# A change to a kernel

A Trainium2 kernel in raw Bass. Each change is traced through the code before it is run; then its result is given, and at the end why.

## The inputs

From the reference program:

~~~python
kernel_name = 'mk_xattn_seq_d4_seqx_r8_398f2a'
~~~

The reference program's inputs, by name, type and shape:

~~~text
x: float32 [16, 128, 256]
ctx_2048: float32 [16, 128, 256]
mask_1x1xSxS2_fc1: float32 [1, 1, 128, 128]
mask_Bx1xSxS2_ff1: float32 [16, 1, 128, 128]
L0_xattn_ln1_s: float32 [256]
L0_xattn_ln1_b: float32 [256]
L0_xattn_w_qkv: float32 [256, 768]
L0_xattn_b_qkv: float32 [768]
L0_xattn_w_ao: float32 [256, 256]
L0_xattn_b_ao: float32 [256]
L0_xattn_ln2_s: float32 [256]
L0_xattn_ln2_b: float32 [256]
L0_xattn_w_q: float32 [256, 256]
L0_xattn_b_q: float32 [256]
L0_xattn_w_kv: float32 [256, 512]
L0_xattn_b_kv: float32 [512]
L0_xattn_w_co: float32 [256, 256]
L0_xattn_b_co: float32 [256]
L0_xattn_ln3_s: float32 [256]
L0_xattn_ln3_b: float32 [256]
L0_xattn_w1: float32 [256, 1024]
L0_xattn_b1: float32 [1024]
L0_xattn_w2: float32 [1024, 256]
L0_xattn_b2: float32 [256]
L1_xattn_ln1_scale: float32 [256]
L1_xattn_ln1_offset: float32 [256]
L1_xattn_wq1: float32 [256, 2048]
L1_xattn_bq1: float32 [2048]
L1_xattn_wk1: float32 [256, 2048]
L1_xattn_bk1: float32 [2048]
L1_xattn_wv1: float32 [256, 2048]
L1_xattn_bv1: float32 [2048]
L1_xattn_wo1: float32 [2048, 256]
L1_xattn_bo1: float32 [256]
L1_xattn_bias_k1: float32 [1, 1, 16, 128]
L1_xattn_bias_v1: float32 [1, 1, 16, 128]
L1_xattn_ln2_scale: float32 [256]
L1_xattn_ln2_offset: float32 [256]
L1_xattn_wq2: float32 [256, 2048]
L1_xattn_bq2: float32 [2048]
L1_xattn_wk2: float32 [256, 2048]
L1_xattn_bk2: float32 [2048]
L1_xattn_wv2: float32 [256, 2048]
L1_xattn_bv2: float32 [2048]
L1_xattn_wo2: float32 [2048, 256]
L1_xattn_bo2: float32 [256]
L1_xattn_bias_k2: float32 [1, 1, 16, 128]
L1_xattn_bias_v2: float32 [1, 1, 16, 128]
L1_xattn_ln_mlp_scale: float32 [256]
L1_xattn_ln_mlp_offset: float32 [256]
L1_xattn_w_fc1: float32 [256, 1024]
L1_xattn_b_fc1: float32 [1024]
L1_xattn_w_fc2: float32 [1024, 256]
L1_xattn_b_fc2: float32 [256]
L2_xattn_w_q: float32 [256, 256]
L2_xattn_w_k: float32 [256, 256]
L2_xattn_w_v: float32 [256, 256]
L2_xattn_w_o: float32 [256, 256]
L2_xattn_alpha: float32 []
L3_xattn_ln1_w: float32 [256]
L3_xattn_ln1_b: float32 [256]
L3_xattn_ln2_w: float32 [256]
L3_xattn_ln2_b: float32 [256]
L3_xattn_maa_x: float32 [256]
L3_xattn_maa_w1: float32 [256, 160]
L3_xattn_maa_w2: float32 [5, 32, 256]
L3_xattn_maa_stack: float32 [1, 5, 256]
L3_xattn_time_decay: float32 [256]
L3_xattn_td_w1: float32 [256, 64]
L3_xattn_td_w2: float32 [64, 256]
L3_xattn_u: float32 [32, 8, 1]
L3_xattn_Wr: float32 [256, 256]
L3_xattn_Wk: float32 [256, 256]
L3_xattn_Wv: float32 [256, 256]
L3_xattn_Wg: float32 [256, 256]
L3_xattn_Wo: float32 [256, 256]
L3_xattn_gn_w: float32 [256]
L3_xattn_gn_b: float32 [256]
L3_xattn_ffn_maa_k: float32 [256]
L3_xattn_ffn_maa_r: float32 [256]
L3_xattn_Wfk: float32 [256, 256]
L3_xattn_Wfr: float32 [256, 256]
L3_xattn_Wfv: float32 [256, 256]
~~~

## The kernel

This version passes the check below. Parts that the changes do not touch are left out, as marked.

~~~python
from contextlib import ExitStack
import numpy as np
import concourse.bass as bass
from concourse import mybir
ALU = mybir.AluOpType
ACT = mybir.ActivationFunctionType
F32 = mybir.dt.float32
F32R = mybir.dt.float32r
AX_X = mybir.AxisListType.X
P = 128
NB = 16
D = 256
# ... lines 13 to 37 left out
COLUMN_AT, at = {}, 0
# ... lines 39 to 73 left out
def wait(eng, sem, value):
    if isinstance(value, int) and value <= 0:
        return
    eng.wait_ge(sem, value)
# ... lines 78 to 120 left out
        self.banks = ctx.enter_context(nc.psum_tensor("banks", [P, 8, 512], F32))
        self.bank = [self.banks[:, i, :] for i in range(8)]
    def col(self, name, k=0, n=1):
        at = COLUMN_AT[name] + k
# ... lines 125 to 135 left out
        _, _, at, rows, cols = next(w for w in WEIGHTS[stage] if w[0] == name)
# ... lines 137 to 143 left out
        for name, dram, at, rows, cols in WEIGHTS.get(stage, []):
# ... lines 145 to 165 left out
        for of in [stage] + LOADED_IN.get(stage, []):
# ... lines 167 to 171 left out
        self.core, self.free = core, [list(r) for r in FREE[stage]]
# ... lines 173 to 181 left out
        before = [r[0] for r in self.free]
        self(name, shape)
        return self.core.place_r(name, next(b for b, r in zip(before, self.free) if r[0] != b), shape)
    def split(self, name, shape):
        before = [r[0] for r in self.free]
        full = self(name, shape)
        at = next(b for b, r in zip(before, self.free) if r[0] != b)
        before = [r[0] for r in self.free]
# ... lines 190 to 203 left out
        self.core, self.nc, self.prefix, self.all = core, core.nc, prefix, []
# ... lines 205 to 221 left out
def new_rows(core, dve, step, stat, p, update, update_ready, bias=None):
# ... lines 223 to 247 left out
def wide_attention(core, stage, n):
# ... lines 249 to 256 left out
    with ExitStack() as ctx:
# ... lines 258 to 284 left out
        bank = core.bank
# ... lines 286 to 371 left out
        def _(pe):
# ... lines 373 to 400 left out
            def project_v(p, g, u):
                if isinstance(p, int) and p == 0:
                    pe.wait_ge(w_ok[g], 3)
                for b in (1, 0):
# ... lines 405 to 407 left out
                    elif b == 0 and g == 0:
# ... lines 409 to 473 left out
            def body(p):
                last = isinstance(p, int) and p == NP - 1
                for g in range(NHG):
# ... lines 477 to 481 left out
                    elif g == 0:
# ... lines 483 to 571 left out
        def _(dve):
# ... lines 573 to 616 left out
            def residual(p):
                new_rows(core, dve, res_ok, stat, p, OUT[:, :].rearrange("p (b d) -> p b d", b=PAIR), out_ok)
            def body(p):
                first = isinstance(p, int) and p == 0
                last = isinstance(p, int) and p == NP - 1
                for g in range(NHG):
# ... lines 623 to 639 left out
                    if g == 0 and not first:
                        residual(p - 1)
# ... lines 642 to 664 left out
            residual(NP - 1)
def narrow_attentions(core):
# ... lines 667 to 679 left out
    with ExitStack() as ctx:
# ... lines 681 to 704 left out
        bank = core.bank
# ... lines 706 to 1028 left out
        def _(dve):
# ... lines 1030 to 1069 left out
            def residual(p):
                dve.wait_ge(out_ok, p + 1)
                dve.wait_ge(x_row_ok, p + 1)
                dve.tensor_tensor(core.x[:, rows_of(p), :], x_row[:, :, :], MISC[:, :].rearrange("p (b d) -> p b d", b=PAIR),
                                  ALU.add).then_inc(added, 1)
# ... lines 1075 to 1101 left out
            def slot(n, r, even):
# ... lines 1103 to 1106 left out
                if not even and r > 0:
                    residual(r - 1)
# ... lines 1109 to 1143 left out
            residual(NR - 1)
# ... lines 1145 to 1159 left out
        bank = core.bank
# ... lines 1161 to 1294 left out
def single_attention(core, stage):
    nc = core.nc
    SCALE = float(D) ** -0.5
    with ExitStack() as ctx:
# ... lines 1299 to 1309 left out
        bank = core.bank
        XT, Q, V, S, T, OUT, QK, VO = bank
# ... lines 1312 to 1448 left out
        def _(dve):
# ... lines 1450 to 1469 left out
            def residual(p):
                dve.wait_ge(out_ready, p + 1)
                dve.scalar_tensor_tensor(core.x[:, pair_of(p), :], halves(OUT), alpha[:, 0:1], core.x[:, pair_of(p), :],
                                         ALU.mult, ALU.add).then_inc(added, 1)
# ... lines 1474 to 1485 left out
            core.wait_loaded(dve, stage, "alpha")
            for p in range(NP):
                row_max(p)
                if p > 0:
                    residual(p - 1)
                if p + 1 < NP:
                    copy_q(p + 1)
                scale_probs(p)
                if p > 0:
                    statistics(p - 1)
                if p + 2 < NP:
                    rows_lo(p + 2)
            residual(NP - 1)
            statistics(NP - 1)
def recurrence(core, stage):
    nc = core.nc
    J = 8
    JJ = 2
    NT = J // JJ
    ROWS_OF = P // NT
    HT = P // J
    F = 5
    FK, FW, FV, FR, FG = range(F)
    R = 32
    RD = 64
    UNITS = KC * PAIR
    pre = "L3_xattn_"
    with ExitStack() as ctx:
        sb = Space(core, stage)
        sem = Signals(core, ctx, "r_")
        maa_w1, maa_w2, maa_w2g, td_w1, td_w2 = (core.weight(stage, n) for n in ("maa_w1", "maa_w2", "maa_w2g", "td_w1", "td_w2"))
        w = {n: core.weight(stage, n) for n in ("Wk", "Wv", "Wr", "Wg", "Wo", "Wfk", "Wfr", "Wfv")}
        state0 = core.weight(stage, "state0").rearrange("p (k b j) -> p k b j", k=KC, b=NB)
        pick = sb("pick", [P, JJ, P])
        head_sum = sb("head_sum", [P, JJ, JJ, HT])
        bonus_w = sb("bonus_w", [P, KC, P])
        mean_w = sb("mean_w", [P, P])
        centre_w = sb("centre_w", [P, P])
        gn_half = sb("gn_half", [P, 2 * KC])
        xn = sb("xn", [P, PAIR, D])
        xa = sb("xa", [P, KC, PAIR, P + 1])
        sx = sb("sx", [P, KC, PAIR, P])
        xmaa = sb("xmaa", [P, KC, PAIR, P])
        low, low_g = sb("low", [P, PT]), sb("low_g", [R, PT])
        mixed = sb("mixed", [P, F, KC, PT])
        td_low = sb("td_low", [RD, PT])
        kT, vT, rT = (sb(n, [P, 2, KC, PT]) for n in ("kT", "vT", "rT"))
        rk = sb("rk", [P, KC, PT])
        bonus = sb("bonus", [P, 2, KC, PT])
        rate = sb("rate", [P, 2, KC, PT])
        g_tanh = sb("g_tanh", [P, KC, PT])
        gate = sb("gate", [P, 2, KC, PT])
        decay = sb("decay", [P, 2, J, P + 1])
        kv = sb("kv", [P, 2, J, P + 1])
        states = sb("states", [P, J, P + 1])
        prod = sb("prod", [P, 2, J, P])
        raw = sb("raw", [P, UNITS * P])
        square = sb("square", [P, UNITS * P])
        log_var = sb("log_var", [P, UNITS * P])
        grstd = sb("grstd", [P, UNITS * P])
        unit_var = sb("unit_var", [P, KC, PT])
        affine = sb("affine", [P, KC, PT])
        zT = sb("zT", [P, KC, PT])
        log2, rstd2, shift2 = (sb(n, [P, PAIR]) for n in ("log2", "rstd2", "shift2"))
        shift1 = sb("shift1", [P, NB])
        xn2 = sb("xn2", [P, PAIR, D])
        xc = sb("xc", [P, KC, PAIR, P + 1])
        sx2 = sb("sx2", [P, KC, PAIR, P])
        xk2, xr2 = sb("xk2", [P, KC, PT]), sb("xr2", [P, KC, PT])
        relu, kkT = sb("relu", [P, KC, PT]), sb("kkT", [P, KC, PT])
        r_tanh = sb("r_tanh", [P, PAIR, D])
        r_gate = sb("r_gate", [P, PAIR, D])
        gated = sb("gated", [P, PAIR, D])
        bank = core.bank
# ... lines 1560 to 1566 stand in the diff
        read = {n: sem(n + "_read") for n in TILES}
        f_ready, f_read = sem("f_ready"), sem("f_read")
        xn_ok, first_ok, shift_ok, xmaa_ok, mix_ok = sem("xn_ok"), sem("first_ok"), sem("shift_ok"), sem("xmaa_ok"), sem("mix_ok")
        v_spread, kv_ok, decay_ok, scan_ok, prod_ok, summed = (sem(n) for n in ("v_spread", "kv_ok", "decay_ok", "scan_ok", "prod_ok", "summed"))
        rk_ok, raw_ok, centred, square_ok, grstd_ok, unit_ok, affine_ok, z_ok = (
            sem(n) for n in ("rk_ok", "raw_ok", "centred", "square_ok", "grstd_ok", "unit_ok", "affine_ok", "z_ok"))
        st_ok, mv2_ok, log2_ok, rstd2_ok, xn2_ok, c_first = (sem(n) for n in ("st_ok", "mv2_ok", "log2_ok", "rstd2_ok", "xn2_ok", "c_first"))
        sx2_ok, xk_ok, relu_ok, r_tanh_ok, result_ok, stored = (sem(n) for n in ("sx2_ok", "xk_ok", "relu_ok", "r_tanh_ok", "result_ok", "stored"))
        g_tanh_ok, shift1_ok, shift2_ok = sem("g_tanh_ok"), sem("shift1_ok"), sem("shift2_ok")
        block = ctx.enter_context(nc.Block())
        ctx_rows = core.cT[:, :, :].rearrange("p k (b t) -> p k b t", b=NB)
        def exists(p):
            return 0 <= p < NP
        def slots(slot):
            for p in range(-1, NP + 2):
                slot(p)
        parity = lambda p: p % 2
        flat = lambda t: t.rearrange("p k b t -> p k (b t)")
        halves = lambda t: t[:, :].rearrange("p (k t) -> p k t", k=KC)
        of_unit = lambda s: (s // PAIR, s % PAIR)
        tokens = lambda b: slice(b * P, (b + 1) * P)
        pair_of = lambda p: slice(p * PAIR, (p + 1) * PAIR)
        @block.sync
        def _(sp):
            core.load(sp, stage)
            for c in range(NP):
                sp.wait_ge(result_ok, c + 1)
                sp.dma_start(core.out[pair_of(c), :, :].rearrange("b t d -> t b d"), core.x[:, pair_of(c), :]).then_inc(stored, DMA)
            sp.wait_ge(stored, NP * DMA)
        @block.gpsimd
        def _(gp):
            gp.memset(pick[:, :, :], 0.0).then_inc(made, 1)
            gp.memset(head_sum[:, :, :, :], 0.0).then_inc(made, 1)
            gp.memset(decay[:, :, :, :], 0.0).then_inc(made, 1)
            gp.wait_ge(made, 3)
            for a in range(NT):
                rows = pick[a * ROWS_OF:(a + 1) * ROWS_OF, :, :].rearrange("p j (h i) -> p j h i", i=J)
                gp.affine_select(out=rows, in_=rows, compare_op=ALU.not_equal, fill=1.0, base=0,
                                 pattern=[[-HT, JJ], [-1, HT], [0, J]], channel_multiplier=1).then_inc(made, 1)
            gp.wait_ge(made, 7)
            for j in range(JJ):
                gp.memset(head_sum[:, j, j, :], 1.0).then_inc(made, 1)
            gp.wait_ge(made, 9)
            for j in range(JJ):
                gp.affine_select(out=head_sum[:, j, j, :], in_=head_sum[:, j, j, :], compare_op=ALU.is_ge, fill=0.0,
                                 base=0, pattern=[[-J, HT]], channel_multiplier=1).then_inc(made, 1)
            gp.wait_ge(made, 11)
            for j in range(JJ):
                gp.affine_select(out=head_sum[:, j, j, :], in_=head_sum[:, j, j, :], compare_op=ALU.is_ge, fill=0.0,
                                 base=J - 1, pattern=[[J, HT]], channel_multiplier=-1).then_inc(made, 1)
            gp.wait_ge(made, 13)
            def add_xa(a, fs):
                for f in fs:
                    gp.wait_ge(f_read, a * F + (f + 1))
                    to = mixed[:, f, :, :].rearrange("p k (b t) -> p k b t", b=PAIR)
                    gp.tensor_tensor(to, to, xa[:, :, :, 1:P + 1], ALU.add).then_inc(mix_ok, 1)
            def finish(c):
                gp.wait_ge(read["ff"], c + 1)
                gp.tensor_tensor(core.x[:, pair_of(c), :], gated[:, :, :], core.x[:, pair_of(c), :], ALU.add).then_inc(result_ok, 1)
            def matrices():
                same_head = lambda t: t.rearrange("p (n h) -> p n h", h=HT)
                for k in range(KC):
                    gp.memset(bonus_w[:, k, :], 1.0).then_inc(made, 1)
                gp.memset(mean_w[:, :], 0.0).then_inc(made, 1)
                gp.wait_ge(made, 16)
                for k in range(KC):
                    gp.affine_select(out=same_head(bonus_w[:, k, :]), in_=same_head(bonus_w[:, k, :]), compare_op=ALU.is_ge, fill=0.0,
                                     base=0, pattern=[[0, J], [-J, HT]], channel_multiplier=1).then_inc(made, 1)
                gp.wait_ge(made, 18)
                for k in range(KC):
                    gp.affine_select(out=same_head(bonus_w[:, k, :]), in_=same_head(bonus_w[:, k, :]), compare_op=ALU.is_ge, fill=0.0,
                                     base=J - 1, pattern=[[0, J], [J, HT]], channel_multiplier=-1).then_inc(made, 1)
                gp.wait_ge(made, 20)
                for k in range(KC):
                    gp.tensor_scalar(bonus_w[:, k, :], bonus_w[:, k, :], core.col(pre + "u", k), None, ALU.mult).then_inc(made, 1)
                for n in range(J):
                    gp.wait_ge(made, 22 + n)
                    gp.affine_select(out=same_head(mean_w[:, :]), in_=same_head(mean_w[:, :]), compare_op=ALU.not_equal, fill=1.0 / J,
                                     base=-n * HT, pattern=[[0, J], [-1, HT]], channel_multiplier=1).then_inc(made, 1)
                gp.wait_ge(made, 30)
                gp.tensor_tensor(centre_w[:, :], core.ident[:, :], mean_w[:, :], ALU.subtract).then_inc(made, 1)
            def slot(p):
                if exists(p + 1):
                    add_xa(p + 1, range(0, F))
                if exists(p - 2):
                    finish(p - 2)
            matrices()
            slots(slot)
        @block.tensor
        def _(pe):
            def spread_v(p, k):
                pe.wait_ge(read["v"], p + 1)
                wait(pe, kv_ok, p * UNITS + k * PAIR)
                for j in range(JJ):
                    for a in range(NT):
                        rows = slice(a * ROWS_OF, (a + 1) * ROWS_OF)
                        mm = pe.matmul(bank[a][:, j * PT:(j + 1) * PT], pick[rows, j, :], vT[rows, parity(p), k, :], start=True, stop=True)
                mm.then_inc(v_spread, 1)
            def sum_heads(p, s):
                n = p * UNITS + s
                pe.wait_ge(prod_ok, n + 1)
                if s == 0:
                    wait(pe, unit_ok, p)
                for j in range(JJ):
                    for a in range(NT):
                        mm = pe.matmul(OG[a * ROWS_OF:(a + 1) * ROWS_OF, s * P:(s + 1) * P], head_sum[:, j, :, :].rearrange("p e h -> p (e h)"),
                                       prod[:, n % 2, a * JJ + j, :], start=(j == 0), stop=(j == JJ - 1))
                mm.then_inc(summed, 1)
            def transposes(to, src):
                for k in range(KC):
                    for b in range(PAIR):
                        mm = pe.transpose(to[:, k * PT + b * P:k * PT + (b + 1) * P], src[:, b, k * P:(k + 1) * P], core.ident[:, :])
                return mm
            def feature_major(to, weight, moving):
                for t in range(KC):
                    for k in range(KC):
                        mm = pe.matmul(to[:, t * PT:(t + 1) * PT], weight[:, k, t * P:(t + 1) * P], moving[:, k, :], start=(k == 0), stop=(k == KC - 1))
                return mm
            def token_major(to, source, weight):
                for b in range(PAIR):
                    for k in range(KC):
                        mm = pe.matmul(to[:, b * D:(b + 1) * D], source[:, k, b * P:(b + 1) * P], weight[:, k, :], start=(k == 0), stop=(k == KC - 1))
                return mm
            def a_transpose(a):
                pe.wait_ge(xn_ok, a * PAIR + PAIR)
                wait(pe, read["r"], a)
                wait(pe, read["xc"], a - 3)
                transposes(Y, xn).then_inc(ready["xa"], 1)
            def a_low(a):
                pe.wait_ge(xmaa_ok, a * KC + KC)
                for m0, m1 in ((0, P), (P, F * R)):
                    at = 0 if m0 == 0 else PT
                    for k in range(KC):
                        mm = pe.matmul(Y[0:m1 - m0, at:at + PT], maa_w1[:, k, m0:m1], flat(xmaa[:, :, :, :])[:, k, :], start=(k == 0), stop=(k == KC - 1))
                mm.then_inc(ready["low"], 1)
            def a_mix(a, fs):
                pe.wait_ge(read["low"], a + 1)
# ... lines 1704 to 1713 stand in the diff
                        mm = pe.matmul(MIX[f][:, k * PT:(k + 1) * PT], src[r0:r0 + R, k * P:(k + 1) * P], rhs[r0:r0 + R, :], start=True, stop=True)
# ... lines 1715 to 1727 stand in the diff
                pe.wait_ge(f_read, a * F + F)
                feature_major(Y, w["Wv"], mixed[:, FV, :, :]).then_inc(ready["v"], 1)
            def project_rate(a):
                pe.wait_ge(read["k"], a + 1)
                pe.wait_ge(read["td"], a + 1)
                for t in range(KC):
                    mm = pe.matmul(X[:, t * PT:(t + 1) * PT], td_w2[:, t * P:(t + 1) * P], td_low[:, :], start=True, stop=True)
                mm.then_inc(ready["rate"], 1)
            def project_r(a):
                pe.wait_ge(mix_ok, a * F + FR + 1)
                pe.wait_ge(read["v"], a + 1)
                feature_major(Y, w["Wr"], mixed[:, FR, :, :]).then_inc(ready["r"], 1)
            def project_g(a):
                pe.wait_ge(read["rate"], a + 1)
                pe.wait_ge(mix_ok, a * F + FG + 1)
                feature_major(X, w["Wg"], mixed[:, FG, :, :]).then_inc(ready["g"], 1)
            def bonus_sums(a):
                pe.wait_ge(rk_ok, a + 1)
                pe.wait_ge(read["g"], a + 1)
                wait(pe, read["rr"], a - 2)
                for k in range(KC):
                    mm = pe.matmul(X[:, k * PT:(k + 1) * PT], bonus_w[:, k, :], rk[:, k, :], start=True, stop=True)
                mm.then_inc(ready["c"], 1)
            def centre(p):
                pe.wait_ge(raw_ok, p + 1)
                pe.wait_ge(read["c"], p + 1)
                pe.matmul(OG[:, :], centre_w[:, :], raw[:, :], start=True, stop=False)
                pe.matmul(OG[:, :], centre_w[:, :], bonus[:, parity(p), :, :].rearrange("p k t -> p (k t)"), start=False, stop=True).then_inc(centred, 1)
            def variance(p):
                pe.wait_ge(square_ok, p + 1)
                wait(pe, read["td"], min(p + 2, NP))
                wait(pe, read["ff"], p - 1)
                pe.matmul(Z[:, :], mean_w[:, :], square[:, :], start=True, stop=True).then_inc(ready["var"], 1)
            def project_out(c):
                pe.wait_ge(z_ok, c + 1)
                pe.wait_ge(read["td"], min(c + 3, NP))
                if c == NP - 1:
                    pe.wait_ge(read["kk"], c)
                token_major(Z, zT, w["Wo"]).then_inc(ready["out"], 1)
            def c_transpose(c):
                pe.wait_ge(xn2_ok, c * PAIR + PAIR)
                pe.wait_ge(read["r"], min(c + 4, NP))
                wait(pe, read["xc"], c)
                transposes(Y, xn2).then_inc(ready["xc"], 1)
            def project_kk(c):
                pe.wait_ge(xk_ok, c * (2 * KC) + KC)
                if c == NP - 2:
                    pe.wait_ge(read["var"], NP)
                else:
                    pe.wait_ge(read["out"], min(c + 2, NP))
                if c == NP - 1:
                    pe.wait_ge(read["ff"], c)
                feature_major(Z, w["Wfk"], xk2).then_inc(ready["kk"], 1)
            def project_rr(c):
                pe.wait_ge(xk_ok, c * (2 * KC) + 2 * KC)
                pe.wait_ge(read["g"], min(c + 4, NP))
                pe.wait_ge(read["c"], min(c + 3, NP))
                wait(pe, read["rr"], c)
                token_major(X, xr2, w["Wfr"]).then_inc(ready["rr"], 1)
            def project_ff(c):
                pe.wait_ge(read["kk"], c + 1)
                if c == NP - 2:
                    pe.wait_ge(read["out"], NP)
                token_major(Z, kkT, w["Wfv"]).then_inc(ready["ff"], 1)
            def slot(p):
                u, a, c, d = exists(p), exists(p + 1), exists(p - 1), exists(p - 2)
                if a:
                    if p + 1 == 0:
                        a_mix(0, (0, 1))
                    a_mix(p + 1, range(2, F))
                    if p + 1 == 0:
                        core.wait_loaded(pe, stage, "td_w1", "td_w2", "Wk", "Wv", "Wr", "Wg")
                    low_rate(p + 1)
                    project_k(p + 1)
# ... lines 1802 to 1850 left out
        def _(act):
# ... lines 1852 to 1862 left out
            def copy_xa(a):
                wait(act, mix_ok, a * F)
                act.activation(xa[:, :, :, 0:1], ctx_rows[:, :, pair_of(a), 1:2], ACT.Copy).then_inc(first_ok, 1)
                act.wait_ge(ready["xa"], a + 1)
                for k in range(KC):
                    done = act.activation(xa[:, k, :, 1:P + 1], halves(Y)[:, k, :].rearrange("p (b t) -> p b t", b=PAIR), ACT.Identity,
                                          scale=core.col(pre + "ln1_w", k), bias=core.col(pre + "ln1_b", k))
                done.then_inc(read["xa"], 1)
            def tanh_low(a):
                act.wait_ge(ready["low"], a + 1)
                act.activation(low[:, :], Y[:, 0:PT], ACT.Tanh)
                act.activation(low_g[:, :], Y[0:R, PT:2 * PT], ACT.Tanh).then_inc(read["low"], 1)
            def tanh_td(a):
                act.wait_ge(ready["td"], a + 1)
                act.activation(td_low[:, :], Z[0:RD, 0:PT], ACT.Tanh).then_inc(read["td"], 1)
            def copy_k(a):
                act.wait_ge(ready["k"], a + 1)
                act.activation(kT[:, parity(a), :, :], halves(X), ACT.Copy).then_inc(read["k"], 1)
            def copy_v(a):
                act.wait_ge(ready["v"], a + 1)
                act.activation(vT[:, parity(a), :, :], halves(Y), ACT.Copy).then_inc(read["v"], 1)
            def copy_r(a):
                act.wait_ge(ready["r"], a + 1)
                act.activation(rT[:, parity(a), :, :], halves(Y), ACT.Copy).then_inc(read["r"], 1)
            def tanh_g(a):
                act.wait_ge(ready["g"], a + 1)
                wait(act, read["g"], a)
                act.activation(g_tanh[:, :, :], halves(X), ACT.Tanh, scale=0.5).then_inc(g_tanh_ok, 1)
            def make_rate(a):
                act.wait_ge(ready["rate"], a + 1)
                for t in range(KC):
                    done = act.activation(rate[:, parity(a), t, :], X[:, t * PT:(t + 1) * PT], ACT.Exp, bias=core.col(pre + "time_decay", t))
                done.then_inc(read["rate"], 1)
            def make_decay(p, s):
                k, b = of_unit(s)
                n = p * UNITS + s
                wait(act, scan_ok, n - 1)
                if s == 0:
                    act.wait_ge(read["rate"], p + 1)
                act.activation(kv[:, n % 2, :, 0:1], state0[:, k, p * PAIR + b, :][:, :, None], ACT.Copy)
                act.activation(decay[:, n % 2, :, 1:P + 1], rate[:, parity(p), k, tokens(b)][:, None, :].to_broadcast([P, J, P]),
                               ACT.Exp, scale=-1.0).then_inc(decay_ok, 1)
            def copy_raw(p):
                act.wait_ge(summed, p * UNITS + UNITS)
                wait(act, centred, p)
                act.activation(raw[:, :], OG[:, :], ACT.Copy).then_inc(raw_ok, 1)
            def square_centred(p):
                act.wait_ge(centred, p + 1)
                wait(act, ready["var"], p)
                act.activation(square[:, :], OG[:, :], ACT.Square).then_inc(square_ok, 1)
            def group_rstd(p):
                act.wait_ge(ready["var"], p + 1)
                act.activation(log_var[:, :], Z[:, :], ACT.Ln, bias=core.eps[:, 0:1]).then_inc(read["var"], 1)
                act.wait_ge(read["var"], p + 1)
                wait(act, unit_ok, p)
                act.activation(grstd[:, :], log_var[:, :], ACT.Exp, scale=-0.5).then_inc(grstd_ok, 1)
            def scale_rows(c):
                act.wait_ge(unit_ok, c + 1)
                wait(act, z_ok, c)
                for k in range(KC):
                    done = act.activation(affine[:, k, :], unit_var[:, k, :], ACT.Identity, scale=gn_half[:, k:k + 1], bias=gn_half[:, KC + k:KC + k + 1])
                done.then_inc(affine_ok, 1)
            def row_rstd(c):
                act.wait_ge(mv2_ok, c * PAIR + PAIR)
                act.activation(log2[:, :], core.mv_new[:, :, 1], ACT.Ln, bias=core.eps[:, 0:1]).then_inc(log2_ok, 1)
                act.wait_ge(log2_ok, c + 1)
                wait(act, xn2_ok, c * PAIR)
                act.activation(rstd2[:, :], log2[:, :], ACT.Exp, scale=-0.5).then_inc(rstd2_ok, 1)
            def copy_xc(c):
                wait(act, xk_ok, c * (2 * KC))
                act.activation(xc[:, :, :, 0:1], ctx_rows[:, :, pair_of(c), 0:1], ACT.Copy).then_inc(c_first, 1)
                act.wait_ge(ready["xc"], c + 1)
                for k in range(KC):
                    done = act.activation(xc[:, k, :, 1:P + 1], halves(Y)[:, k, :].rearrange("p (b t) -> p b t", b=PAIR), ACT.Identity,
                                          scale=core.col(pre + "ln2_w", k), bias=core.col(pre + "ln2_b", k))
                done.then_inc(read["xc"], 1)
            def square_relu(c):
                act.wait_ge(ready["kk"], c + 1)
                act.activation(relu[:, :, :], halves(Z), ACT.Relu).then_inc(relu_ok, 1)
                act.wait_ge(relu_ok, c + 1)
                wait(act, ready["ff"], c)
                act.activation(kkT[:, :, :], relu[:, :, :], ACT.Square).then_inc(read["kk"], 1)
            def sigmoid_rr(c):
                act.wait_ge(ready["rr"], c + 1)
                act.activation(r_tanh[:, :, :], halves(X), ACT.Tanh, scale=0.5).then_inc(read["rr"], 1)
                act.wait_ge(read["rr"], c + 1)
                wait(act, read["ff"], c)
                act.activation(r_gate[:, :, :], r_tanh[:, :, :], ACT.Copy, scale=0.5, bias=0.5).then_inc(r_tanh_ok, 1)
            def slot(p):
                u, a, c, d = exists(p), exists(p + 1), exists(p - 1), exists(p - 2)
                if c:
                    square_centred(p - 1)
                if d:
                    normalise2(p - 2)
                if c:
                    group_rstd(p - 1)
                if d and p == NP:
                    copy_xc(p - 2)
                if u:
# ... lines 1962 to 1971 stand in the diff
                    make_rate(p + 1)
                    copy_r(p + 1)
                if exists(p + 2):
                    normalise(p + 2)
                if a:
                    tanh_g(p + 1)
                if d and p != NP:
                    copy_xc(p - 2)
                if a:
                    make_decay(p + 1, 0)
                if exists(p + 2):
                    copy_xa(p + 2)
                if d:
                    square_relu(p - 2)
                    sigmoid_rr(p - 2)
                if c:
                    row_rstd(p - 1)
                if exists(p + 2):
                    tanh_low(p + 2)
                if u:
                    copy_raw(p)
                if a:
                    make_decay(p + 1, 1)
            rstd_scalar(core, act, root)
            act.activation(gn_half[:, 0:KC], core.col(pre + "gn_w", 0, KC), ACT.Copy, scale=0.5)
            act.activation(gn_half[:, KC:2 * KC], core.col(pre + "gn_b", 0, KC), ACT.Copy, scale=0.5).then_inc(root, 1)
            act.wait_ge(root, 2)
            core.wait_loaded(act, stage, "state0")
            act.wait_ge(made, 3)
            normalise(0)
            copy_xa(0)
            tanh_low(0)
            slots(slot)
        @block.vector
        def _(dve):
            def shift_a(a):
                dve.wait_ge(first_ok, a + 1)
                dve.wait_ge(read["xa"], a + 1)
                dve.tensor_tensor(sx[:, :, :, :].rearrange("p k b t -> p (k b) t"), xa[:, :, :, 0:P].rearrange("p k b t -> p (k b) t"),
                                  xa[:, :, :, 1:P + 1].rearrange("p k b t -> p (k b) t"), ALU.subtract).then_inc(shift_ok, 1)
                dve.wait_ge(shift_ok, a + 1)
                for k in range(KC):
                    dve.scalar_tensor_tensor(xmaa[:, k, :, :], sx[:, k, :, :], core.col(pre + "maa_x", k), xa[:, k, :, 1:P + 1],
                                             ALU.mult, ALU.add).then_inc(xmaa_ok, 1)
            def mix(a):
                for f in range(F):
                    dve.wait_ge(f_ready, a * F + (f + 1))
                    for k in range(KC):
                        done = dve.scalar_tensor_tensor(mixed[:, f, k, :], MIX[f][:, k * PT:(k + 1) * PT],
                                                        core.col(pre + "maa_stack", f * KC + k), flat(sx[:, :, :, :])[:, k, :], ALU.add, ALU.mult)
                    done.then_inc(f_read, 1)
            def make_gate(a):
                dve.wait_ge(g_tanh_ok, a + 1)
                dve.scalar_tensor_tensor(gate[:, parity(a), :, :], g_tanh[:, :, :], 1.0, halves(X), ALU.add, ALU.mult).then_inc(read["g"], 1)
            def make_bonus(a):
                dve.wait_ge(ready["c"], a + 1)
                dve.wait_ge(read["v"], a + 1)
                dve.tensor_tensor(bonus[:, parity(a), :, :], halves(X), vT[:, parity(a), :, :], ALU.mult).then_inc(read["c"], 1)
            def weigh_keys(p, s):
                k, b = of_unit(s)
                n = p * UNITS + s
                dve.wait_ge(read["k"], p + 1)
                dve.wait_ge(v_spread, p * KC + k + 1)
                wait(dve, scan_ok, n - 1)
                dve.tensor_tensor(kv[:, n % 2, :, 1:P + 1].rearrange("p (a j) t -> p a j t", j=JJ), VB[:, :, :, b, :],
                                  kT[:, parity(p), k, tokens(b)][:, None, None, :].to_broadcast([P, NT, JJ, P]), ALU.mult).then_inc(kv_ok, 1)
            def scan(p, s):
                n = p * UNITS + s
                dve.wait_ge(kv_ok, n + 1)
                dve.wait_ge(decay_ok, n + 1)
                wait(dve, prod_ok, n)
                dve.tensor_tensor_scan(states[:, :, :].rearrange("p j t -> p (j t)"), decay[:, n % 2, :, :].rearrange("p j t -> p (j t)"),
                                       kv[:, n % 2, :, :].rearrange("p j t -> p (j t)"), 0.0, ALU.mult, ALU.add).then_inc(scan_ok, 1)
            def times_r(p, s):
                k, b = of_unit(s)
                n = p * UNITS + s
                dve.wait_ge(scan_ok, n + 1)
                dve.wait_ge(read["r"], p + 1)
                wait(dve, summed, n - 1)
                dve.tensor_tensor(prod[:, n % 2, :, :], states[:, :, 0:P],
                                  rT[:, parity(p), k, tokens(b)][:, None, :].to_broadcast([P, J, P]), ALU.mult).then_inc(prod_ok, 1)
            def unit_variance(c):
                dve.wait_ge(grstd_ok, c + 1)
                wait(dve, affine_ok, c)
                dve.tensor_tensor(unit_var[:, :, :], halves(OG), halves(grstd), ALU.mult).then_inc(unit_ok, 1)
            def residual(c):
                dve.wait_ge(ready["out"], c + 1)
                rows = pair_of(c)
                dve.tensor_tensor(core.x[:, rows, :], core.x[:, rows, :], halves(Z), ALU.add).then_inc(read["out"], 1)
                dve.wait_ge(read["out"], c + 1)
                for b in range(PAIR):
                    dve.bn_stats(core.stats[:, b, :], core.x[:, c * PAIR + b, :]).then_inc(st_ok, 1)
                dve.wait_ge(st_ok, c * PAIR + PAIR)
                wait(dve, xn2_ok, c * PAIR)
                wait(dve, log2_ok, c)
                for b in range(PAIR):
                    dve.bn_aggr(core.mv_new[:, b, :], core.stats[:, b, :]).then_inc(mv2_ok, 1)
            def row_shift(c):
                dve.wait_ge(rstd2_ok, c + 1)
                dve.wait_ge(mv2_ok, c * PAIR + PAIR)
                wait(dve, xn2_ok, c * PAIR)
                dve.scalar_tensor_tensor(shift2[:, :], core.mv_new[:, :, 0], -1.0, rstd2[:, :], ALU.mult, ALU.mult).then_inc(shift2_ok, 1)
            def shift_c(c):
                dve.wait_ge(read["xc"], c + 1)
                dve.wait_ge(c_first, c + 1)
                wait(dve, xk_ok, c * (2 * KC))
                dve.tensor_tensor(sx2[:, :, :, :].rearrange("p k b t -> p (k b) t"), xc[:, :, :, 0:P].rearrange("p k b t -> p (k b) t"),
                                  xc[:, :, :, 1:P + 1].rearrange("p k b t -> p (k b) t"), ALU.subtract).then_inc(sx2_ok, 1)
                dve.wait_ge(sx2_ok, c + 1)
                wait(dve, ready["rr"], c)
                for to, n in ((xk2, "ffn_maa_k"), (xr2, "ffn_maa_r")):
                    for k in range(KC):
                        dve.scalar_tensor_tensor(to[:, k, :].rearrange("p (b t) -> p b t", b=PAIR), sx2[:, k, :, :], core.col(pre + n, k),
                                                 xc[:, k, :, 1:P + 1], ALU.mult, ALU.add).then_inc(xk_ok, 1)
            def gate_ff(c):
                dve.wait_ge(r_tanh_ok, c + 1)
                dve.wait_ge(ready["ff"], c + 1)
                wait(dve, result_ok, c)
                dve.tensor_tensor(gated[:, :, :], halves(Z), r_gate[:, :, :], ALU.mult).then_inc(read["ff"], 1)
            def multiply_rk(a):
                dve.wait_ge(read["r"], a + 1)
                dve.wait_ge(read["k"], a + 1)
                wait(dve, ready["c"], a)
                dve.tensor_tensor(rk[:, :, :], rT[:, parity(a), :, :], kT[:, parity(a), :, :], ALU.mult).then_inc(rk_ok, 1)
            def times_gate(c):
                dve.wait_ge(affine_ok, c + 1)
                dve.wait_ge(read["g"], c + 1)
                wait(dve, ready["out"], c)
                dve.tensor_tensor(zT[:, :, :], affine[:, :, :], gate[:, parity(c), :, :], ALU.mult).then_inc(z_ok, 1)
            def unit(p, s):
                weigh_keys(p, s)
                scan(p, s)
                times_r(p, s)
            def slot(p):
                u, a, c, d = exists(p), exists(p + 1), exists(p - 1), exists(p - 2)
                if d:
                    row_shift(p - 2)
                if u:
                    weigh_keys(p, 0)
                    make_bonus(p)
                    scan(p, 0)
                    times_r(p, 0)
                if a:
# ... lines 2115 to 2131 stand in the diff
                    multiply_rk(p + 1)
                    make_gate(p + 1)
                if d and p != NP:
                    shift_c(p - 2)
# ... lines 2136 to 2147 stand in the diff
            dve.scalar_tensor_tensor(shift1[:, :], core.mv[:, :, 0], -1.0, core.rstd[:, :], ALU.mult, ALU.mult).then_inc(shift1_ok, 1)
            shift_a(0)
            slots(slot)
def store_stage(core):
    nc = core.nc
    with ExitStack() as ctx:
        stored = ctx.enter_context(nc.semaphore("stored"))
        block = ctx.enter_context(nc.Block())
        @block.sync
        def _(sp):
            sp.dma_start(core.out.rearrange("b t d -> t b d"), core.x[:, :, :]).then_inc(stored, DMA)
            sp.wait_ge(stored, DMA)
def build_program(nc, dram, out):
    with ExitStack() as ctx:
        core = Core(nc, ctx, dram, out)
        for stage in STAGES:
            if stage == "l0_self":
                narrow_attentions(core)
            elif stage == "l0_mlp":
                mlp(core, stage, "L0_xattn_ln3_s", "L0_xattn_ln3_b", "L0_xattn_b1", ACT.Gelu_apprx_tanh)
            elif stage == "l1_first":
                wide_attention(core, stage, 1)
            elif stage == "l1_second":
                wide_attention(core, stage, 2)
            elif stage == "l1_mlp":
                mlp(core, stage, "L1_xattn_ln_mlp_scale", "L1_xattn_ln_mlp_offset", "L1_xattn_b_fc1", ACT.Gelu)
            elif stage == "l2":
                single_attention(core, stage)
            elif stage == "l3":
                recurrence(core, stage)
        if STAGES[-1] != "l3":
            store_stage(core)
PLAIN = ["L0_xattn_w_qkv", "L0_xattn_w_ao", "L0_xattn_w_q", "L0_xattn_w_kv", "L0_xattn_w_co", "L0_xattn_w1", "L0_xattn_w2",
         "L1_xattn_wq1", "L1_xattn_wk1", "L1_xattn_wv1", "L1_xattn_wq2", "L1_xattn_wk2", "L1_xattn_wv2",
         "L1_xattn_w_fc1", "L1_xattn_w_fc2", "L2_xattn_w_q", "L2_xattn_w_k", "L2_xattn_w_v", "L3_xattn_maa_w1", "L3_xattn_td_w1", "L3_xattn_td_w2"]
TRANSPOSED = ["L2_xattn_w_o", "L3_xattn_Wr", "L3_xattn_Wk", "L3_xattn_Wv",
              "L3_xattn_Wg", "L3_xattn_Wo", "L3_xattn_Wfk", "L3_xattn_Wfr", "L3_xattn_Wfv"]
def kernel(**inputs):
    import concourse.bacc as bacc
    from concourse.bass_utils import run_bass_kernel_spmd
    a = {k: np.asarray(v) for k, v in inputs.items()}
    def by_value(t):
        heads = t.reshape(t.shape[:-1] + (KC, 16, 2, 4))
        n = heads.ndim
        return np.ascontiguousarray(heads.transpose(tuple(range(n - 3)) + (n - 1, n - 2, n - 3)).reshape(t.shape))
    for n in ("L3_xattn_gn_w", "L3_xattn_gn_b"):
        a[n] = by_value(a[n])
    for n in ("L3_xattn_Wv", "L3_xattn_Wg"):
        a[n] = by_value(a[n].T).T
    a["L3_xattn_Wo"] = by_value(a["L3_xattn_Wo"])
    arrays = {
        "x": a["x"],
        "ctx_t": np.ascontiguousarray(a["ctx_2048"].reshape(TOK, D).T),
        "state0": np.ascontiguousarray(a["ctx_2048"][:, 2:10, :].reshape(NB, KC, P, 2, 4).transpose(2, 1, 0, 4, 3)).reshape(P, D),
        "mask_self": a["mask_1x1xSxS2_fc1"].reshape(P, P),
        "mask_cross": np.ascontiguousarray(a["mask_Bx1xSxS2_ff1"].reshape(NB, P, P)),
        "columns": np.ascontiguousarray(np.concatenate([a[n].reshape(-1, P) for n, _ in COLUMNS]).T),
        "maa_w2": np.ascontiguousarray(a["L3_xattn_maa_w2"].reshape(5 * 32, D)[:P]),
        "maa_w2g": np.ascontiguousarray(a["L3_xattn_maa_w2"].reshape(5 * 32, D)[P:]),
        "alpha": np.ascontiguousarray(np.broadcast_to(a["L2_xattn_alpha"].reshape(1, 1), (P, 1))),
    }
    for n, of in ROWS.items():
        arrays["row_" + n] = np.ascontiguousarray(np.broadcast_to(a[of], (P, D)))
    for n in PLAIN:
        arrays[n] = a[n]
    for n in ("L1_xattn_wo1", "L1_xattn_wo2"):
        for g in range(NHG):
            arrays[f"{n}_{g}"] = np.ascontiguousarray(a[n][g * HG * P:(g + 1) * HG * P])
    for n in TRANSPOSED:
        arrays[n] = np.ascontiguousarray(a[n].T)
    nc = bacc.Bacc("TRN2", target_bir_lowering=False, num_devices=1)
    dram = {n: nc.dram_tensor("in_" + n, v.shape, mybir.dt.from_np(v.dtype), kind="ExternalInput").ap()
            for n, v in arrays.items()}
    out = nc.dram_tensor("out", (NB, P, D), F32, kind="ExternalOutput").ap()
# ... lines 2222 to 2224 left out
~~~

## The check

Each version is built for the chip and then run in the instruction-level simulator with its race detector on. The run must end, and the outputs must be finite and agree with the reference within bounds. A version can fail by a data race, a semaphore race, a deadlock, NaN or inf, wrong values, a read of memory that it has not written, or a refusal by the build. The simulator fills memory that was never written with NaN and refuses most reads of bytes that still belong to an earlier tile. The race detector takes semaphore waits and drains, with what follows from them, as order. Queue order serves between TensorE's matmuls and transposes, except in the row-tile case below; on another engine it does not order a compute instruction's write after an earlier compute instruction's read, whatever the distance. It also counts as data races, when nothing orders them, two engines on one PSUM bank and 32-partition quadrant, reads included; two matmuls from different row tiles of one tiling mode into one bank and quadrant; and two Pool instructions in which different Q7 cores both read or both write the same 16 partitions, the cores being counted from each operand's start partition. A wait on an engine's compute instruction covers its earlier compute instructions. Most reads of SBUF or PSUM bytes last written under another tensor's name are refused, padding included.

## Change 1, to the kernel above

~~~diff
--- before.py
+++ after.py
@@ -1560,7 +1560,7 @@
         VB = core.banks[:, 0:NT, :].rearrange("p a (j b t) -> p a j b t", j=JJ, b=PAIR)
         OG = bank[4]
         X, Y, Z = bank[5], bank[6], bank[7]
-        MIX = [Y, X, Z, Y, X]
+        MIX = [Y, X, Y, X, Y]
         root, rstep, made = sem("root"), sem("rstep"), sem("made")
         TILES = ["xa", "low", "td", "k", "r", "v", "rate", "g", "out", "xc", "kk", "rr", "ff", "c", "var"]
         ready = {n: sem(n + "_ready") for n in TILES}
@@ -1704,10 +1704,8 @@
                 for f in fs:
                     if f == 1:
                         wait(pe, read["c"], a)
-                    elif f == 2:
-                        wait(pe, read["var"], a - 1)
-                    elif f > 2:
-                        pe.wait_ge(f_read, a * F + (f - 2))
+                    elif f > 1:
+                        pe.wait_ge(f_read, a * F + (f - 1))
                     r0 = R * f if f < FG else 0
                     src, rhs = (maa_w2, low) if f < FG else (maa_w2g, low_g)
                     for k in range(KC):
@@ -1715,13 +1713,13 @@
                     mm.then_inc(f_ready, 1)
             def low_rate(a):
                 pe.wait_ge(mix_ok, a * F + FW + 1)
-                pe.wait_ge(f_read, a * F + 3)
+                wait(pe, read["var"], a - 1)
                 for k in range(KC):
                     mm = pe.matmul(Z[0:RD, 0:PT], td_w1[:, k, :], mixed[:, FW, k, :], start=(k == 0), stop=(k == KC - 1))
                 mm.then_inc(ready["td"], 1)
             def project_k(a):
                 pe.wait_ge(mix_ok, a * F + FK + 1)
-                pe.wait_ge(f_read, a * F + F)
+                pe.wait_ge(f_read, a * F + 4)
                 feature_major(X, w["Wk"], mixed[:, FK, :, :]).then_inc(ready["k"], 1)
             def project_v(a):
                 pe.wait_ge(mix_ok, a * F + FV + 1)
@@ -1962,10 +1960,11 @@
                     make_decay(p, 2)
                 if a:
                     tanh_td(p + 1)
+                if c:
+                    scale_rows(p - 1)
+                if a:
                     copy_k(p + 1)
                     copy_v(p + 1)
-                if c:
-                    scale_rows(p - 1)
                 if u:
                     make_decay(p, 3)
                 if a:
@@ -2115,17 +2114,19 @@
                     mix(p + 1)
                 if d and p == NP:
                     shift_c(p - 2)
+                if c:
+                    unit_variance(p - 1)
                 if u:
                     weigh_keys(p, 1)
                     scan(p, 1)
                 if c:
-                    unit_variance(p - 1)
+                    times_gate(p - 1)
                 if u:
                     times_r(p, 1)
                     weigh_keys(p, 2)
                     scan(p, 2)
                 if c:
-                    times_gate(p - 1)
+                    residual(p - 1)
                 if u:
                     times_r(p, 2)
                 if a:
@@ -2136,12 +2137,7 @@
                 if exists(p + 2):
                     shift_a(p + 2)
                 if u:
-                    weigh_keys(p, 3)
-                    scan(p, 3)
-                if c:
-                    residual(p - 1)
-                if u:
-                    times_r(p, 3)
+                    unit(p, 3)
                 if d:
                     gate_ff(p - 2)
             rstd_vector(core, dve, root, rstep)
~~~

### Trace

1. The hunks, in order.
   - `MIX` becomes `[Y, X, Y, X, Y]`: f=2 moves from Z (bank 7) to Y (6), f=3 from Y to X (5), f=4 from X to Y.
   - `a_mix`: f=2, 3, 4 wait `f_read` at `a*F + (f-1)`. The `read["var"]` wait leaves f=2.
   - `low_rate`: `f_read >= a*F+3` becomes `read["var"] >= a-1`. `project_k`: `f_read` a*F+5 becomes a*F+4.
   - ScalarE slot: `scale_rows(p-1)` moves ahead of `copy_k`, `copy_v`.
   - VectorE slot: `unit_variance(p-1)` goes before `weigh_keys(p, 1)`, `times_gate(p-1)` before `times_r(p, 1)`, `residual(p-1)` before `times_r(p, 2)`.
   - VectorE tail: `unit(p, 3)` replaces its three separate calls.

2. Does each mix write find its bank drained? For a=0: f=0 writes Y after `read["low"] >= 1`, and f=1 writes X. f=2 writes Y after `f_read >= 1`, the drain of f=0. f=3 writes X after `f_read >= 2`, the drain of f=1. f=4 writes Y after `f_read >= 3`, the drain of f=2. For a=5 the same values are 26, 27 and 28. VectorE's `mix` uses the same `MIX[f]` list, so reader and writer name the same bank. While VectorE reads f=2 in Y, TensorE may write f=3 in X, a different bank.

3. Can row tiles meet? The K=32 operands start at partitions 0, 32, 64, 96 and, for f=4, 0. In Y, row tiles 0, 64 and 0 follow each other; in X, 32 then 96. TensorE queue order does not serve across different row tiles of one tiling mode in one bank and quadrant. Each pair is separated by `f_ready`, VectorE's read and `f_read`, a semaphore chain, so no overlap remains.

4. What follows in X and Y? `project_k` writes X after `f_read >= a*F+4`, the drain of f=3, X's last mix tile. f=4 now lives in Y, and `project_v` still waits `f_read >= a*F + F` before writing Y. `mixed[:, FK]` is complete through `mix_ok >= a*F+1`. `kT` of that parity was last read in slot p-1, before the `mix` whose count `project_k` awaits, so `copy_k` is still ordered after those reads.

5. Is Z free at `low_rate(a)`? For a=1 the var wait is void. The previous Z tile is td(0), and `project_rate(0)`, earlier on TensorE, waited `read["td"] >= 1`. For a=4 it waits `read["var"] >= 3`, so variance(2) is drained. variance(2) waited `read["ff"] >= 1`, ff(0) followed kk(0)'s drain, and kk(0) waited `read["out"] >= 2`.
   The thin case is a=3: variance(1) waits `ff >= 0`, which is void, while out(0) was in Z. `square_ok >= 2` stands behind `raw_ok`, from `copy_raw(1)`. That follows `row_rstd(0)` in ScalarE's slot 1, and `row_rstd(0)` waited `mv2_ok >= 2`, after `read["out"] >= 1`. The drain is ordered. out(p-1) waits td(p+1), so it cannot overwrite td either.

6. Does moving the var wait create a cycle? TensorE formerly stopped at f=2 for var and at f=3 for `f_read >= a*F+1`. Now f=2 stops for the latter. VectorE's `mix(p+1)` needs only f=0 and f=1 to release it, and these were issued ahead. `group_rstd(p-1)` comes early in ScalarE's slot, ahead of `tanh_td(p+1)`. variance(p-1) had to precede the old f=2 on TensorE, so it also precedes `low_rate`.

7. Does ScalarE now block on something it feeds? `scale_rows(p-1)` waits `unit_ok >= p`. `unit_variance(p-1)` needs `grstd_ok >= p`, produced earlier in the ScalarE slot, and VectorE past `mix(p+1)`, which needs none of `copy_k`, `copy_v` or `make_decay(p,3)`. `scan(p,1)` uses decay(p,1), from the previous slot's end. `make_decay(p,3)` waits `scan_ok >= 4p+2`, which is scan(p,1), and that needs nothing from `copy_k(p+1)`. For p=8 (NP=8) the branch is `row_shift(6)`, `shift_c(6)`, `unit_variance(7)`, `times_gate(7)`, `residual(7)`, `gate_ff(6)`, in the old relative order.

8. Are the buffers of the moved VectorE calls guarded? `unit_variance` reads OG; `sum_heads(p,0)` waits `unit_ok >= p` before overwriting it. `times_gate(p-1)` rewrites `zT` after `ready["out"] >= p-1`, so project_out(p-2) has read it. `gate` of parity p-1 is rewritten by `make_gate(p+1)`. Now `residual(p-1)` in between waits `ready["out"] >= p`, and `project_out` waited `z_ok >= p`, so the write after the read has an explicit chain.

9. Are the `residual(p-1)` buffers guarded? `core.stats` was last read by `bn_aggr` of c-1, and `row_shift` waited that `mv2_ok`. `core.mv_new` is rewritten only after `xn2_ok >= 2c` and `log2_ok >= c`, covering `row_shift`, `normalise2` and `row_rstd`. Those ScalarE steps lie in the previous slot or at this slot's start, so the waits can be met. Z is next written by `project_kk`, which waits `read["out"]`, or after `residual(7)` by `project_ff(6)` through `read["out"] >= 8`, or after `residual(0)` by `variance(1)`, ordered by the chain of step 5.

10. Can `residual(p-1)` before `times_r(p,2)` deadlock? It needs `project_out(p-1)`, whose printed waits are `z_ok >= p` and `read["td"]`, both earlier. For c=7 there is also `read["kk"] >= 7`, fed by `shift_c(6)`, which is earlier at p=8. A cycle would need TensorE to queue a step awaiting later VectorE work first, such as `sum_heads(p,2)`, `bonus_sums(p+1)`, `project_rr(p-2)` or `a_low(p+2)`. That TensorE order is left out.
    The printed passing code narrows it partly: its `make_gate(p+1)` had to be ordered after `times_gate(p-1)` through TensorE. So project_out(p-1) or a step behind `times_r(p,2)` already stood before the steps feeding `make_gate`. Which one is not printed.

11. Does the tail keep its order? `unit(p,3)` runs weigh, scan and `times_r`, as before without the residual. `scan` waits `prod_ok >= 4p+3`, from `times_r(p,2)`, which now follows the residual. `times_r(p,3)` waits `summed >= 4p+2`, from sum_heads(p,1). No new operand, shape or name appears, so the build has nothing new to refuse.

12. Weighing: bank rotation, row tiles, Z ownership and reused buffers all close on printed waits. The riskiest new access is the `low_rate` write into Z without an `f_read` wait, closed by `wait(pe, read["var"], a - 1)` and the chain of step 5. The one open point is the unseen TensorE place of `project_out` against the earlier `residual`, where a fault would be a deadlock. The printed lines show none, so the forecast is a pass.

Verdict before the run: it passes the check (chance of passing: 70 in 100).

### Result

The version passed the check. It also gave the right result on a Trainium2 chip.

## Why change 1 passed

A near version failed with a data race:

~~~text
PsumBankConflict: PSUM bank conflict (core 0): PE WRITE(banks) and the earlier PE WRITE(banks) both use PSUM bank 6, partitions 0-31, and nothing orders them: the earlier instruction is PE instruction #11110 and engine PE is only synchronized with PE instructions through #11108. PSUM collision: two Tensor Engine matmuls from different row tiles (stationary operands at SBUF partitions 0 and 64, tiling mode 32x128) write the same PSUM bank quadrant (partitions 0-127 and 0-127) without ordering. The PE array runs different row tiles of one tiling mode concurrently; on trn2 this is NRT error 1004 (PSUM_COLLISION) at 4 or more fp32 columns per matmul and silently wrong sums at 1-2 columns.
[cut]
~~~

From that version to this one:

~~~diff
--- before.py
+++ after.py
@@ -1706,5 +1706,5 @@
                         wait(pe, read["c"], a)
                     elif f > 1:
-                        pe.wait_ge(f_read, a * F + (f - 2))
+                        pe.wait_ge(f_read, a * F + (f - 1))
                     r0 = R * f if f < FG else 0
                     src, rhs = (maa_w2, low) if f < FG else (maa_w2g, low_g)
~~~

The easiest place to break is the mix rotation. With `MIX = [Y, X, Y, X, Y]`, f=0, 2 and 4 share bank 6, with stationary rows at partitions 0, 64 and 0; f=1 and 3 share X at 32 and 96. The check's rule, which the PSUM skill page also states, is that queue order does not order different row tiles of one tiling mode writing one bank and quadrant. So in this kernel each tile from f=2 on waits for the drain of the tile two before it, which orders the two matmuls and also keeps the tile from overwriting what VectorE has not read: `pe.wait_ge(f_read, a * F + (f - 1))`. For a=0, f=2 then waits for 1, the read of f=0, which itself waited for `f_ready`.

The near version differs in that line alone, with `f - 2`. There f=2 waits for `a * F`, which covers only the previous pair, and f=4 waits for `a * F + 2`, which covers f=1 but not f=2. The message reports two matmuls in bank 6 with stationary operands at 0 and 64 and no order. The pair is likely f=0 and f=2; f=2 and f=4 have the same partitions. The `f - 2` offset was enough in the kernel before the change, whose list `[Y, X, Z, Y, X]` repeated a bank only after three tiles.

The trace in hindsight. The forecast was right. Steps 2 and 3 decide it: the waits 1, 2, 3 for a=0 and 26, 27, 28 for a=5 recount correctly, and step 3 names the row tiles 0, 64, 0 in Y and 32, 96 in X; the near version's message reports 0 and 64 in Y's bank 6. Step 12 ranks the `low_rate` write as riskiest; the near run instead exposes the `a_mix` wait, which steps 2 and 3 had closed. Step 6 (f=0 and f=1 issued ahead) and step 10 (the place of `project_out`) rest partly on left-out TensorE order. The pass settles step 10's open deadlock question for the simulator, and the chip run gave the right result.

To carry over. When a rotation of PSUM banks is shortened, recount for every tile which earlier tile last held its bank and whether the wait reaches that tile's drain; TensorE queue order does not help where the two matmuls use different row tiles of one tiling mode.
